# A change to a kernel

A Trainium2 kernel in raw Bass for eight cores. Each change is traced through the code before it is run; then its result is given, and at the end why.

## The inputs

From the reference program:

~~~python
kernel_name = 'mk_recurrent_d1_jaxref_1024_1282f0'
~~~

The reference program's inputs, by name, type and shape, before any split over the cores:

~~~text
L0_attn_hidden: float32 [16, 2048, 1024]
L0_attn_norm1_w: float32 [1024]
L0_attn_norm2_w: float32 [1024]
L0_attn_g_wq: float32 [1024, 1024]
L0_attn_g_kv_down: float32 [1024, 256]
L0_attn_g_k_up: float32 [256, 256]
L0_attn_g_v_up: float32 [256, 256]
L0_attn_g_wo: float32 [1024, 1024]
L0_attn_l_wq: float32 [1024, 1024]
L0_attn_l_wk: float32 [1024, 256]
L0_attn_l_wv: float32 [1024, 256]
L0_attn_l_wo: float32 [1024, 1024]
L0_ffn_W_fc: float32 [4096, 1024]
L0_ffn_b_fc: float32 [4096]
L0_ffn_A_fc: float32 [16, 1024]
L0_ffn_B_fc: float32 [4096, 16]
L0_ffn_W_proj: float32 [1024, 4096]
L0_ffn_b_proj: float32 [1024]
L0_ffn_A_proj: float32 [16, 4096]
L0_ffn_B_proj: float32 [1024, 16]
~~~

## The kernel

This version passes the check below. Parts that the changes do not touch are left out, as marked.

~~~python
import math
import numpy as np
import concourse.bass as bass
import concourse.mybir as mybir
from concourse.bass_utils import run_bass_kernel_spmd
F32 = mybir.dt.float32
F16 = mybir.dt.float16
BF16 = mybir.dt.bfloat16
I32 = mybir.dt.int32
AF = mybir.ActivationFunctionType
ALU = mybir.AluOpType
AXX = mybir.AxisListType.X
D = 1024
LAT = 256
T = 2048
NSEQ = 2
F = 4096
PI = math.pi
TWO_PI = 2.0 * math.pi
EPS_LN = 1e-5
EPS_RMS = 1e-6
BASES = (1000000.0, 10000.0)
MAGIC = 12582912.0
ACT_COMBO_SET = 6
ACT_TRIG_SET = 9
ACT_GELU_SET = 10
ACT_SILU_SET = 18
CALLS = [(0, 0), (1, 0), (0, 1), (1, 1)]
UNITS = [(s, a, sp) for s, a in CALLS for sp in range(4)]
# ... lines 30 to 46 left out
CORES = list(range(-1, 17))
EMPTY = {-1: 64, 16: 24}
STEPS = {c: 8 * len(steps(*UNITS[c][1:])) if 0 <= c < 16 else 0 for c in CORES}
PACE = {c: 3 if STEPS[c] == 24 else 1 for c in CORES}
TICKS = {c: STEPS[c] * PACE[c] or EMPTY[c] for c in CORES}
T0, N0 = {}, {}
_t = _n = 0
for _c in CORES:
# ... lines 55 to 57 left out
T_END, N_STEPS = _t + 12, _n
STEP, TICK = [], []
for _c in range(16):
    _bl = steps(*UNITS[_c][1:])
    for _p in range(8):
        for _i, (_parts, _tri) in enumerate(_bl):
            TICK.append(T0[_c] + PACE[_c] * (len(STEP) - N0[_c]))
            STEP.append((_c, _p, _parts, _tri, _i == 0, _i == len(_bl) - 1))
STEP_AT = {_t: _n for _n, _t in enumerate(TICK)}
MASKS = [0]
for _s in STEP:
    MASKS.append(MASKS[-1] + (1 if _s[3] else 0))
PAIR_END = [_n for _n, _s in enumerate(STEP) if _s[5]]
def width(n):
    parts = STEP[n][2]
    return min(p[1] for p in parts), max(p[2] for p in parts)
V_TICK, VALUES = [], {}
for _n, _s in enumerate(STEP):
    _t = TICK[_n] + 2 * PACE[_s[0]]
    if _n > 0:
        _t = max(_t, V_TICK[-1] + (4 if _s[4] else 0))
    while len(VALUES.get(_t, [])) >= 2:
        _t += 1
    V_TICK.append(_t)
    VALUES.setdefault(_t, []).append(_n)
N_PT = 8
N_Q = 64
QUANT = {7: 10, 8: 5, 9: 6, 10: 7, 11: 6, 12: 7, 13: 6, 14: 6, 15: 11}
CHUNKS = {-1: [(0, _c) for _c in range(8)], 0: [(0, _c) for _c in range(8, 12)],
          1: [(0, _c) for _c in range(12, 16)], 2: [(1, _c) for _c in range(8)],
          3: [(1, _c) for _c in range(8, 16)]}
def piece_cost(kind, u):
    if kind in ("lat", "q", "o"):
        return [512] * 8
    if kind == "kv":
        return [256] * (4 if UNITS[u][1] == 0 else 16)
    if kind == "kt":
        return [128] * 2
    if kind in ("sc1", "sc2"):
        return [128]
    return [128] * 8
def project_pieces(u):
    lat = [("lat", u, lc) for lc in range(2)] if UNITS[u][1] == 0 else []
    tiles = [[("q", u, t, 0), ("q", u, t, 1), ("kv", u, t)] for t in range(4)]
    turns = [[("qt", u, t), ("kt", u, t)] for t in range(4)]
    return lat, tiles, turns
# ... lines 104 to 110 left out
        lat, p, x = project_pieces(c + 1)
# ... lines 112 to 128 left out
        q0 = sum(QUANT[k] for k in QUANT if k < c)
        extra = extra + [[("cor", q0 + i, 0), ("cor", q0 + i, 1)] for i in range(QUANT[c])]
    out, done = [], 0
    for i, pc in enumerate(seq):
        out.append(pc)
        while done < len(extra) and (done + 1) * (len(seq) - lead - tail) <= (i + 1 - lead) * len(extra):
            out += extra[done]
            done += 1
    return out
SLOT, FIRST, DONE = {}, {}, {}
FILL, ORDER = {}, []
EMIT = {}
X_TICK = {}
for _c in CORES:
    FILL[_c] = pieces(_c)
    _costs = [(pc, piece_cost(pc[0], pc[1])) for pc in FILL[_c]]
    _total = sum(sum(k) for _, k in _costs)
    _room = TICKS[_c] - (5 if TICKS[_c] > 32 else 8)
    _spent, _tick = 0, T0[_c]
    for pc, ks in _costs:
        SLOT[pc] = len(SLOT)
        ORDER.append(pc)
        early = T0[_c]
        if pc[0] in ("qt", "kt"):
            early = DONE[("kv",) + pc[1:]] + 7
        elif pc[0] == "o":
            early = V_TICK[N0[_c] - 1 if _c < 16 else N_STEPS - 1] + 4
        elif pc[0] == "st":
            early = DONE[("o",) + pc[1:] + (1,)] + 3
        elif pc[0] == "xt" and _c == -1:
# ... lines 159 to 167 left out
        if pc[0] in ("lat", "q") and pc[1] not in X_TICK:
# ... lines 169 to 171 left out
            else:
                X_TICK[_u] = T0[_u - 2] + 4
            early = max(early, X_TICK[_u] + 3)
        if SLOT[pc] >= 2:
            early = max(early, DONE[ORDER[SLOT[pc] - 2]] + 1)
        for k in ks:
            while _tick < early or (_c >= 0 and _spent > (_tick - T0[_c] + 1) * _total / _room):
                _tick += 1
            FIRST.setdefault(pc, _tick)
            EMIT.setdefault(_tick, []).append(pc)
            _spent += k
        DONE[pc] = _tick
def fbank(pc):
    return 6 + SLOT[pc] % 2
def fcount(pc):
    return SLOT[pc] // 2
AGENDA = {e: {} for e in ("DVE", "ACT", "POOL", "SP")}
def at(engine, tick, *item):
    AGENDA[engine].setdefault(tick, []).append(item)
for _P, _e in enumerate(PAIR_END):
    _t = V_TICK[_e]
    at("ACT", _t + 1, "ln", _P)
    at("ACT", _t + 1, "ex", _P)
    at("DVE", _t + 2, "mul", _P)
for _n, _s in enumerate(STEP):
    if _s[3]:
        at("POOL", TICK[_n] + 1, "mask", _n)
_last = -3
for _k in [k for c in sorted(CHUNKS) for k in CHUNKS[c]]:
    _t = max(_last + 3, FIRST[("xt",) + _k] - 7)
# ... lines 202 to 217 left out
for _i in range(N_W2):
    _t = T0[3] + 7 * _i
# ... lines 220 to 223 left out
for _i in range(64):
    _t = _m0 + (_m1 - _m0) * _i // 64
    at("SP", _t, "mx_load", _i)
    at("DVE", _t + 1, "mx", _i)
N_LORA = 7
for _i in range(N_LORA):
    _t = T0[7] + 8 + 10 * _i
# ... lines 231 to 233 left out
for _i in range(4):
    at("SP", T0[15] + 2 + 8 * _i, "f_load", _i)
at("POOL", DONE[("o", 7, 3, 1)] + 1, "wo2")
for _i in range(N_Q):
    _t = FIRST[("cor", _i, 0)]
    at("SP", _t - 8, "q_load", _i)
    at("ACT", _t - 4, "q_round", _i)
    at("POOL", _t - 3, "q_int", _i, 0)
    at("POOL", _t - 2, "q_int", _i, 1)
    at("SP", DONE[("cor", _i, 1)] + 2, "q_store", _i)
for _u in range(1, 16):
    at("SP", X_TICK[_u], "x_turn", _u)
for pc in SLOT:
    _d = DONE[pc]
    if pc[0] in ("lat", "cor"):
        at("ACT", _d + 1, *pc)
    elif pc[0] in ("q", "qt", "kt", "lt", "sc1", "sc2"):
        at("DVE", _d + 1, *pc)
    elif pc[0] in ("xt", "st"):
# ... lines 253 to 266 left out
            if UNITS[pc[1]][1] == 0:
                at("ACT", _d + 2, "r2", pc[1], pc[2])
            at("SP", _d + 2, "st", pc[1], pc[2])
URGENT = {"mul": 0, "ln": 0, "ex": 0, "mask": 0, "ln_a": 1.5}
def agenda(engine, tick):
    return sorted(AGENDA[engine].get(tick, []), key=lambda it: URGENT.get(it[0], 1 if it in SLOT else 2))
class Count:
    def __init__(self, sem):
        self.sem, self.n = sem, 0
    def up(self, ins):
        ins.then_inc(self.sem, 1)
        self.n += 1
def build_program():
    nc = bass.Bass("TRN2", target_bir_lowering=False)
    def inp(name, shape):
        return nc.dram_tensor(name, shape, F32, kind="ExternalInput").ap()
# ... lines 283 to 292 left out
    out = nc.dram_tensor("out", [NSEQ, T, D], F32, kind="ExternalOutput").ap()
    def scratch(name, shape):
        return nc.dram_tensor(name, shape, BF16, kind="Internal").ap()
# ... lines 296 to 301 left out
    NCOL = 106368
    arena = nc.alloc_sbuf_tensor("arena", [128, NCOL], BF16)
    top = [0]
    def take(ncols, dtype=BF16, rows=(0, 128), dims=None):
        off = top[0]
        top[0] = off + ncols
        assert top[0] <= NCOL, top[0]
        ap = arena[rows[0]:rows[1], off:off + ncols]
        if dtype != BF16:
            ap = ap.bitcast(dtype)
        if dims is not None:
            kw = {f"f{i}": d for i, d in enumerate(dims)}
            ap = ap.rearrange(f"p ({' '.join(kw)}) -> p {' '.join(kw)}", **kw)
        return ap
    id_bf, id_f16, id_f32, ones_bf = take(128), take(128, F16), take(256, F32), take(64)
# ... lines 317 to 330 left out
    xnf.append(take(4096, dims=(4, 8, 128)))
# ... lines 332 to 341 left out
    vb.append(take(4096, dims=(16, 2, 128)))
# ... lines 343 to 358 left out
    r_end = top[0]
    top[0] = r_off
    ltmp, lstg = take(2048, F32), take(1024)
    top[0] = r_off
    mxb = [take(2048, F32) for _ in range(2)]
    top[0] = r_off
    qwi = [take(2048, F32) for _ in range(2)]
    qw_i = take(1024)
    assert top[0] <= r_end
    top[0] = r_end
    qw_o = [take(1024) for _ in range(2)]
    r_end = top[0]
    bT_fc, a_fc = take(4096, rows=(0, 16)), take(1024, rows=(0, 16))
    top[0] = r_end
    a_pj, bT_pj = take(4096, rows=(32, 48)), take(1024, rows=(32, 48))
    top[0] = r_end
    wst, wtmp = take(1024), take(2048, F32)
    top[0] = s_off
    st_q = take(16384, F32, dims=(8, 1024))
    top[0] = v_off
    st_d, st_k, st_v = take(4096, F32, dims=(8, 256)), take(1024, F32, dims=(2, 256)), take(1024, F32, dims=(2, 256))
    top[0] = A0
# ... lines 381 to 383 left out
    top[0] = P0
# ... lines 385 to 387 left out
    top[0] = k1_off
# ... lines 389 to 395 left out
    ps = nc.alloc_psum_tensor("ps", [128, 4096], F32)
    ps16 = ps[:].bitcast(F16)
    psbf = ps[:].bitcast(BF16)
    def bank(i):
        return ps[:, 512 * i:512 * (i + 1)]
    def sem(name):
        return nc.alloc_semaphore(name=name)
    def sems(name, n):
        return [nc.alloc_semaphore(name=f"{name}{i}") for i in range(n)]
# ... lines 405 to 413 left out
    qw_in, qy_set, qi_set, qw_st = sems("qw_in", 2), sem("qy_set"), sem("qi_set"), sems("qw_st", 2)
    tT_st = sems("tT_st", 2)
    x_in, ln_ss, ln_rstd = sems("x_in", 2), sem("ln_ss"), sem("ln_rstd")
    xn_set, rms_ss, r1_set, xn_st = sem("xn_set"), sem("rms_ss"), sem("r1_set"), sems("xn_st", 2)
    fl_ps, fl_ev = sems("fl_ps", 2), sems("fl_ev", 2)
    xnf_in, ss_set, rs_set, nrm_set, trn_set, rope_set = (
        sems("xnf_in", 2), sem("ss_set"), sem("rs_set"), sem("nrm_set"), sem("trn_set"), sem("rope_set"))
    cos_set = sem("cos_set")
    qk_ps, exp_set, msk_set, pv_ps = sem("qk_ps"), sem("exp_set"), sem("msk_set"), sem("pv_ps")
# ... lines 423 to 428 left out
    N_POOL, N_DVE = 5, 5
    N_PAIR = len(PAIR_END)
    def load_table(s, set_id):
        s.add_instruction(mybir.InstLoadActFuncSet(
            name=nc.get_next_instruction_name(), act_func_set_id=set_id, ins=[], outs=[]))
    def tile(u, t):
        s, a, sp = UNITS[u]
        return 4 * u + t, s, 4 * sp + t, 16 * s + 4 * sp + t
    turns = [pc for pc in SLOT if pc[0] in ("xt", "st")]
    def turn_no(pc):
        return turns.index(pc)
    def turned_in(pc):
        return xnf[0][:, pc[2]] if pc[0] == "xt" and pc[1] == 0 and pc[2] < 4 else tT[turn_no(pc) % 2]
# ... lines 442 to 455 left out
    def w_rows(w, k):
        return w[128 * k:128 * (k + 1), :]
    def quant_tile(w, i):
        if i < 32:
            return w[0][128 * i:128 * (i + 1), :]
        j = i - 32
        return w[1][128 * (j // 4):128 * (j // 4 + 1), 1024 * (j % 4):1024 * (j % 4 + 1)]
    def pe_program(t):
        def free(pc):
            if fcount(pc) > 0:
                t.wait_ge(fl_ev[SLOT[pc] % 2], fcount(pc))
        def full(pc, i):
            i.then_inc(fl_ps[SLOT[pc] % 2], 1)
        def input_in(u):
            if u == 0:
                for k in (2, 3):
                    pc = ("xt", 0, k)
                    t.wait_ge(fl_ev[SLOT[pc] % 2], fcount(pc) + 1)
            else:
                t.wait_ge(xnf_in[u % 2], 16 * ((u + 1) // 2))
        def lat(pc):
            _, u, lc = pc
            if lc == 0:
                input_in(u)
            if u == 0 and lc == 0:
                t.wait_ge(w1_set, 11)
            free(pc)
            for k in range(8):
                i = t.matmul(bank(fbank(pc)), kvd[:, k, 128 * lc:128 * (lc + 1)], xnf[u % 2][:, :, k, :],
                             start=(k == 0), stop=(k == 7))
                if k == 7:
                    full(pc, i)
                yield
# ... lines 489 to 501 left out
        def keyval(pc):
# ... lines 503 to 505 left out
            b = bank(fbank(pc))
            if UNITS[u][1] == 0:
                for lc in range(2):
                    t.wait_ge(fl_ev[SLOT[("lat", u, lc)] % 2], fcount(("lat", u, lc)) + 1)
                for j, w in enumerate((kup, vup)):
                    for lc in range(2):
                        i = t.matmul(b[:, 256 * j:256 * (j + 1)], latf[:, lc, cols], w[:, lc, :],
# ... lines 513 to 553 left out
        def lora_turn(pc):
            j = pc[1]
            c0 = 1024 * fbank(pc)
            t.wait_ge(l_set, 1 if j < 4 else 2)
            free(pc)
            for k in range(8):
                i = t.transpose(psbf[0:16, c0 + 128 * k:c0 + 128 * (k + 1)],
                                lstg[:, 16 * (8 * j + k):16 * (8 * j + k + 1)], id_bf)
                if k == 7:
                    full(pc, i)
                yield
# ... lines 565 to 577 left out
        def correct(pc):
            _, i, half = pc
            if half == 0:
                t.wait_ge(qi_set, 2 * i + 1)
                if i == 0:
                    t.wait_ge(l_set, N_LORA)
                    t.wait_ge(lt_set, 5)
            else:
                t.wait_ge(qi_set, 2 * i + 2)
            free(pc)
            b = bank(fbank(pc))
            for j in range(4):
                k = 4 * half + j
                t.matmul(b[:, 128 * j:128 * (j + 1)], qw_i[:, 128 * k:128 * (k + 1)], id_bf, start=(j == 0), stop=False)
                yield
            for j in range(4):
                k = 4 * half + j
# ... lines 595 to 606 left out
        def turn_rows(pc):
# ... lines 608 to 612 left out
            else:
                o = ("o",) + pc[1:] + (1,)
                src = s1b[tile(pc[1], pc[2])[0] % 2]
                t.wait_ge(fl_ev[SLOT[o] % 2], fcount(o) + 1)
            free(pc)
            for k in range(8):
                i = t.transpose(psbf[:, c0 + 128 * k:c0 + 128 * (k + 1)], src[:, 128 * k:128 * (k + 1)], id_bf)
# ... lines 620 to 625 left out
        def spare(c):
            for pc in FILL[c]:
                for _ in kinds[pc[0]](pc):
                    yield
        def scores(n):
            u, p, parts, tri, first, last = STEP[n]
            if n == N0[u]:
                for pc in (("qt", u, 3), ("kt", u, 3), ("kv", u, 3)):
                    t.wait_ge(fl_ev[SLOT[pc] % 2], fcount(pc) + 1)
            if n >= 2:
                t.wait_ge(exp_set, n - 1)
            for kc, s0, s1, q0 in parts:
                for h in range(2):
                    i = t.matmul(bank(2 * (n % 2) + h)[:, s0:s1],
                                 k1f[u // 4 % 2][64 * h:64 * h + 64, p // 4, 128 * kc:128 * (kc + 1)],
                                 q1f[u % 2][64 * h:64 * h + 64, p, q0:q0 + s1 - s0], start=True, stop=True)
            i.then_inc(qk_ps, 1)
        def values(n):
            u, p, parts, tri, first, last = STEP[n]
            if tri:
                t.wait_ge(msk_set, MASKS[n] + 1)
            else:
                t.wait_ge(exp_set, n + 1)
            if first and 8 * u + p > 0:
                t.wait_ge(mul_set, 8 * u + p)
            for j, (kc, s0, s1, q0) in enumerate(parts):
                for h in range(2):
                    t.matmul(bank(4)[64 * h:64 * h + 64, q0:q0 + s1 - s0],
                             vb[u // 4 % 2][:, kc, p // 4, 64 * h:64 * h + 64], ptb[n % N_PT][:, h, s0:s1],
                             start=(first and j == 0), stop=(last and j == len(parts) - 1))
            sums = [(s0, s1, q0) for _, s0, s1, q0 in parts]
            if all(q0 == s0 for s0, s1, q0 in sums):
                s0, s1 = width(n)
                sums = [(s0, s1, s0)]
            for j, (s0, s1, q0) in enumerate(sums):
                for h in range(2):
                    i = t.matmul(bank(5)[64 * h:64 * h + 64, q0:q0 + s1 - s0], ones_bf, ptb[n % N_PT][:, h, s0:s1],
                                 start=(first and j == 0), stop=(last and j == len(sums) - 1))
            i.then_inc(pv_ps, 1)
# ... lines 665 to 679 left out
        for sp in range(8):
            t.wait_ge(fx_in[sp % 2], 16 * (sp // 2 + 1))
            for fk in range(32):
                n = 32 * sp + fk
                if sp == 0 and fk % 8 == 0:
                    t.wait_ge(wfc_in[fk // 8], 16)
                if sp == 0 and fk == 0:
                    t.wait_ge(mul_set, N_PAIR)
                if n >= 4:
                    t.wait_ge(gl_set, n - 3)
                for k in range(8):
                    i = t.matmul(bank(fk % 4), wfcT[:, fk, k, :], fx[sp % 2][:, :, k, :],
# ... lines 692 to 706 left out
    def act_program(s_):
        seq = Count(act_seq)
        def rsqrt(src, tmp, dst, n, eps, done):
            seq.up(s_.activation(tmp, src, AF.Ln, scale=1.0 / n, bias=eps))
            s_.wait_ge(act_seq, seq.n)
            s_.activation(dst, tmp, AF.Exp, scale=-0.5).then_inc(done, 1)
        def exponent(n):
            q0, q1 = width(n)
            s_.wait_ge(qk_ps, n + 1)
            if n >= N_PT:
                s_.wait_ge(pv_ps, n - N_PT + 1)
            s_.activation(ptb[n % N_PT][:, :, q0:q1],
                          ps[:, 1024 * (n % 2):1024 * (n % 2 + 1)].rearrange("p (h q) -> p h q", h=2)[:, :, q0:q1],
                          AF.Exp, scale=0.125).then_inc(exp_set, 1)
        def item(kind, *arg):
            if kind == "ln":
                P = arg[0]
# ... lines 724 to 730 left out
            elif kind == "lat":
                u, lc = arg
                pc = ("lat", u, lc)
                b = SLOT[pc] % 2
                s_.wait_ge(fl_ps[b], fcount(pc) + 1)
                if lc == 0 and u > 0:
                    last = ("kv", u - 1, 3)
                    s_.wait_ge(fl_ps[SLOT[last] % 2], fcount(last) + 1)
                s_.activation(latf[:, lc, :], bank(fbank(pc)), AF.Copy).then_inc(fl_ev[b], 1)
            elif kind == "norm_r":
                n = 4 * arg[0] + arg[1]
# ... lines 742 to 791 left out
            elif kind == "cor":
                i, half = arg
                wi = i // 32
                pc = ("cor", i, half)
                b = SLOT[pc] % 2
                s_.wait_ge(fl_ps[b], fcount(pc) + 1)
                if half == 0 and i >= 2:
                    s_.wait_ge(qw_st[i % 2], 16 * (i // 2))
                s_.activation(qw_o[i % 2][:, 512 * half:512 * (half + 1)], bank(fbank(pc)), AF.Copy,
                              scale=scl[:, 2 * wi:2 * wi + 1]).then_inc(fl_ev[b], 1)
            else:
                raise AssertionError(kind)
# ... lines 804 to 824 left out
        for tick in range(T0[16] + TICKS[16], T_END):
            for it in agenda("ACT", tick):
                item(*it)
        s_.wait_ge(b_in, 32)
        last = ("o", 15, 3, 1)
        s_.wait_ge(mul_set, N_PAIR)
        s_.wait_ge(fl_ps[SLOT[last] % 2], fcount(last) + 1)
        for sp in range(8):
            load_table(s_, ACT_GELU_SET)
            for fk in range(32):
                n = 32 * sp + fk
                s_.wait_ge(fc_ps, n + 1)
                if fk == 0 and sp > 0:
                    s_.wait_ge(pj_ps, 8 * sp)
                s_.activation(h2[:, fk, :], bank(fk % 4), AF.Gelu, bias=bfc[:, fk:fk + 1]).then_inc(gl_set, 1)
            load_table(s_, ACT_SILU_SET)
            for tci in range(4):
# ... lines 842 to 844 left out
    def dve_program(v):
        seq = Count(dve_seq)
        def follow(ins):
            seq.up(ins)
            v.wait_ge(dve_seq, seq.n)
        def rope_angles():
            v.wait_ge(inv_set, 1)
            v.wait_ge(pool_const, N_POOL)
            angles(v, 0, follow)
        squares = []
        def squares_free(sem_, value):
            if squares:
                v.wait_ge(*squares.pop())
            squares.append((sem_, value))
        def permuted(dst, src, col):
            src6 = src.rearrange("p (a b c d e) -> p a b c d e", a=2, b=2, c=4, d=32, e=2)
            dst6 = dst.rearrange("p (a c b e d) -> p a c b e d", a=2, c=4, b=2, e=2, d=32)
            for a in range(2):
                for b in range(2):
                    i = v.tensor_scalar(dst6[:, a, :, b], src6[:, a, b].transpose([0, 1, 3, 2]), col, None, ALU.mult)
            return i
        def halves(ap):
            return ap.rearrange("p (h i two) -> p h two i", two=2, i=32)
        def heads(ap):
            return ap.rearrange("p (h two i) -> p h two i", two=2, i=32)
# ... lines 870 to 887 left out
        def w2(i):
            k = i % 8
            v.wait_ge(w2_in, 16 * (i + 1) if i < 8 else 16 * (8 + 2 * (i - 7)))
            if i > 0:
                v.wait_ge(w2_st, 16 * i)
            col = n12[:, 8 + k:9 + k]
            if i < 8:
                permuted(wst, wtmp, col).then_inc(w2_set, 1)
            else:
                v.tensor_scalar(wst[:, 0:256].rearrange("p (h two i) -> p h two i", two=2, i=32),
                                halves(wtmp[:, 0:256]), col, None, ALU.mult)
                v.tensor_scalar(wst[:, 256:512], wtmp[:, 256:512], col, None, ALU.mult).then_inc(w2_set, 1)
        def maximum(i):
            b, wi = i % 2, i // 32
            v.wait_ge(mx_in[b], 16 * (i // 2 + 1))
            v.tensor_reduce(lncol[:, 20 + b:21 + b], mxb[b], AXX, ALU.max,
                            apply_absolute_value=True).then_inc(mx_free, 1)
            v.wait_ge(mx_free, i + 1)
            mx = lncol[:, 16 + wi:17 + wi]
            if i % 32 == 0:
                v.tensor_copy(mx, lncol[:, 20 + b:21 + b]).then_inc(mx_set, 1)
            else:
                v.wait_ge(mx_set, i)
                v.tensor_tensor(mx, mx, lncol[:, 20 + b:21 + b], ALU.max).then_inc(mx_set, 1)
# ... lines 912 to 924 left out
        def item(kind, *arg):
            pc = (kind,) + arg
            if pc in SLOT:
                b = SLOT[pc] % 2
                v.wait_ge(fl_ps[b], fcount(pc) + 1)
                src = bank(fbank(pc))
                c0 = 1024 * fbank(pc)
            if kind == "mul":
                P = arg[0]
                u, pr = P // 8, P % 8
                v.wait_ge(rec_set, P + 1)
                if u >= 2 and pr == 0:
                    old = ("o", u - 2, 3, 1)
                    v.wait_ge(fl_ps[SLOT[old] % 2], fcount(old) + 1)
                v.tensor_tensor(attn_m[u % 2][:, pr, :], bank(4), rec, ALU.mult).then_inc(mul_set, 1)
            elif kind in ("q", "kv"):
                n, s, c, m = tile(arg[0], arg[1])
                a = UNITS[arg[0]][1]
                rcol = (r1b if a == 0 else r2b)[:, m:m + 1]
                if kind == "q":
                    if arg[2] == 0:
                        v.wait_ge(r1_set if a == 0 else r2_set, m + 1)
                    v.tensor_scalar(qk[n % 2][:, 512 * arg[2]:512 * (arg[2] + 1)], src, rcol, None,
                                    ALU.mult).then_inc(fl_ev[b], 1)
                else:
                    u = arg[0]
                    v.tensor_scalar(qk[n % 2][:, 1024:1280], src[:, 0:256], rcol, None, ALU.mult)
                    if u >= 8 and u % 4 == 0 and arg[1] == 0:
                        v.wait_ge(pv_ps, N0[u - 4])
                    v.tensor_scalar(vb[u // 4 % 2][:, c], src[:, 256:512].rearrange("p (a x) -> p a x", a=2), rcol,
                                    None, ALU.mult).then_inc(fl_ev[b], 1)
            elif kind == "norm_a":
                n = 4 * arg[0] + arg[1]
                kv = ("kv",) + arg
                v.wait_ge(fl_ev[SLOT[kv] % 2], fcount(kv) + 1)
                squares_free(ss_set, n + 1)
                follow(v.tensor_tensor(sqj[:, 0:1280], qk[n % 2], qk[n % 2], ALU.mult))
                v.tensor_reduce(lnc[n % 2][:, 0:20], sqj[:, 0:1280].rearrange("p (h i) -> p h i", i=64), AXX,
# ... lines 963 to 972 left out
            elif kind == "turn":
# ... lines 974 to 985 left out
                i.then_inc(trn_set, 1)
                if n >= 2:
                    old = ("kt", (n - 2) // 4, (n - 2) % 4)
                    v.wait_ge(fl_ps[SLOT[old] % 2], fcount(old) + 1)
                cosb = tab[a][0][:, c, :].unsqueeze(1).broadcast_to([128, 40, 32])
                v.tensor_tensor(qkr[n % 2].rearrange("p (h i) -> p h i", i=32), qkn.rearrange("p (h i) -> p h i", i=32),
                                cosb, ALU.mult).then_inc(cos_set, 1)
# ... lines 993 to 1003 left out
            elif kind == "kt":
# ... lines 1005 to 1008 left out
                v.tensor_copy(k1f[u // 4 % 2][:, :, 128 * c:128 * (c + 1)],
                              ps16[:, c0:c0 + 256].rearrange("p (a q) -> p a q", a=2)).then_inc(fl_ev[b], 1)
            elif kind == "o":
                u, t_, half = arg
                n, s, c, m = tile(u, t_)
                if half == 0:
                    v.wait_ge(ld_in[n % 2], 16 * (n // 2 + 1))
                    if n >= 2:
                        v.wait_ge(s_st[n % 2], 16 * (n // 2))
                    old = ("st", (n - 2) // 4, (n - 2) % 4)
                    if old in SLOT:
                        v.wait_ge(fl_ps[SLOT[old] % 2], fcount(old) + 1)
                cols = slice(512 * half, 512 * (half + 1))
                v.scalar_tensor_tensor(s1b[n % 2][:, cols], src, 1.0, ld[n % 2][:, cols], ALU.bypass,
                                       ALU.add).then_inc(fl_ev[b], 1)
                if half == 1 and UNITS[u][1] == 0:
                    v.wait_ge(fl_ev[b], fcount(pc) + 1)
                    if m >= 2:
                        v.wait_ge(r2_set, m - 1)
# ... lines 1028 to 1041 left out
            elif kind == "ln_b":
# ... lines 1043 to 1045 left out
                if m >= 2:
                    v.wait_ge(xn_st[m % 2], 16 * (m // 2))
                    old = ("xt", (m - 2) // 16, (m - 2) % 16)
                    v.wait_ge(fl_ps[SLOT[old] % 2], fcount(old) + 1)
                v.tensor_scalar(xt[m % 2], xb[m % 2], st[:, 1:2], st[:, 4:5], ALU.add, ALU.mult).then_inc(xn_set, 1)
                v.tensor_scalar(st[:, 5:6], st[:, 2:3], st[:, 4:5], st[:, 4:5], ALU.mult, ALU.mult).then_inc(rms_ss, 1)
            elif kind == "w1":
# ... lines 1053 to 1095 left out
        for tick in range(T_END):
# ... lines 1097 to 1118 left out
    def pool_program(p):
        def wo_load(w, done):
            for gp in range(2):
                for h in range(2):
                    r0 = 512 * gp + 256 * h
                    p.dma_start(out=wo[64 * h:64 * h + 64, 4 * gp:4 * gp + 4, :],
                                in_=w[r0:r0 + 256, :].rearrange("(k r) n -> r k n", k=4)).then_inc(done, 16)
        def item(kind, *arg):
            if kind == "mask":
                n = arg[0]
                tri = STEP[n][3]
                p.wait_ge(exp_set, n + 1)
                for j, (which, col) in enumerate(tri):
                    ap = ptb[n % N_PT][:, :, col:col + 128]
                    if which == "c":
                        i = p.affine_select(out=ap, in_=ap, pattern=[[0, 2], [1, 128]], compare_op=ALU.is_ge, fill=0.0,
                                            base=0, channel_multiplier=-1)
                    else:
                        i = p.affine_select(out=ap, in_=ap, pattern=[[0, 2], [-1, 128]], compare_op=ALU.is_ge,
                                            fill=0.0, base=-1, channel_multiplier=1)
                i.then_inc(msk_set, 1)
            elif kind == "q_int":
                i, half = arg
                p.wait_ge(qy_set, i + 1)
                if i > 0:
                    old = ("cor", i - 1, half)
                    p.wait_ge(fl_ps[SLOT[old] % 2], fcount(old) + 1)
                cols = slice(512 * half, 512 * (half + 1))
                p.tensor_scalar(qw_i[:, cols], qwi[i % 2][:, cols], MAGIC, None, ALU.subtract).then_inc(qi_set, 1)
            elif kind == "wo1":
                p.wait_ge(sin_set, 4)
                wo_load(g_wo, wo1_in)
            elif kind == "wo2":
                old = ("o", 7, 3, 1)
                p.wait_ge(fl_ps[SLOT[old] % 2], fcount(old) + 1)
                wo_load(l_wo, wo2_in)
            else:
                raise AssertionError(kind)
# ... lines 1157 to 1169 left out
        def follow(ins):
            seq.up(ins)
            p.wait_ge(pool_seq, seq.n)
        angles(p, 1, follow)
        for tick in range(T_END):
# ... lines 1175 to 1195 left out
    def sp_program(q):
        def fx_load(sp):
            if sp >= 2:
                q.wait_ge(fc_ps, 32 * (sp - 1))
            q.dma_start(out=fx[sp % 2].rearrange("p t k q -> p t (k q)"),
                        in_=xnT[4 * sp:4 * sp + 4].rearrange("t p n -> p t n")).then_inc(fx_in[sp % 2], 16)
        def wfc_load(j):
            q.dma_start(out=wfcT[:, 8 * j:8 * j + 8].rearrange("p t k q -> p t (k q)"),
                        in_=wqT[8 * j:8 * j + 8].rearrange("t p n -> p t n")).then_inc(wfc_in[j], 16)
        def item(kind, *arg):
# ... lines 1206 to 1220 left out
            elif kind == "turn_store":
                pc = arg
                j = turn_no(pc)
                b = SLOT[pc] % 2
                q.wait_ge(fl_ev[b], fcount(pc) + 1)
                dst = xnT[16 * pc[1] + pc[2]] if pc[0] == "xt" else s1T[tile(pc[1], pc[2])[3]]
                if 2 <= j < 6:
                    q.wait_ge(tT_st[j % 2], 16 * (j // 2))
                q.dma_start(out=dst, in_=turned_in(pc).rearrange("p k q -> p (k q)")).then_inc(tT_st[j % 2], 16)
            elif kind == "x_turn":
# ... lines 1231 to 1238 left out
                    q.wait_ge(w1_set, 11)
                if u >= 2:
                    last = ("kv", u - 2, 3)
                    q.wait_ge(fl_ps[SLOT[last] % 2], fcount(last) + 1)
                q.dma_start(out=xnf[u % 2].rearrange("p t k q -> p t (k q)"),
                            in_=src[m:m + 4].rearrange("t p n -> p t n")).then_inc(xnf_in[u % 2], 16)
            elif kind == "ld":
                u, t_ = arg
                n, s, c, m = tile(u, t_)
                src = xnd if UNITS[u][1] == 0 else s1d
                if n >= 2:
                    old = ("o", (n - 2) // 4, (n - 2) % 4, 1)
                    q.wait_ge(fl_ev[SLOT[old] % 2], fcount(old) + 1)
                q.dma_start(out=ld[n % 2], in_=src[128 * m:128 * (m + 1), :]).then_inc(ld_in[n % 2], 16)
            elif kind == "st":
                u, t_ = arg
                n, s, c, m = tile(u, t_)
                for half in range(2):
                    pc = ("o", u, t_, half)
                    q.wait_ge(fl_ev[SLOT[pc] % 2], fcount(pc) + 1)
                dst = s1d if UNITS[u][1] == 0 else sdd
                q.dma_start(out=dst[128 * m:128 * (m + 1), :], in_=s1b[n % 2]).then_inc(s_st[n % 2], 16)
            elif kind == "w2_load":
# ... lines 1262 to 1275 left out
                    q.dma_start(out=w2d[128 * (i - 8):128 * (i - 7), 1024:1536], in_=wst[:, 0:512]).then_inc(w2_st, 16)
            elif kind == "wq2":
                last = ("kv", 7, 3)
                q.wait_ge(fl_ps[SLOT[last] % 2], fcount(last) + 1)
                q.wait_ge(w2_st, 16 * N_W2)
                w3 = w2d.rearrange("(k p) n -> p k n", k=8)
                q.dma_start(out=wq, in_=w3[:, :, 0:1024]).then_inc(wq2_in, 16)
# ... lines 1283 to 1308 left out
            elif kind == "q_load":
# ... lines 1310 to 1314 left out
                if i >= 2:
                    q.wait_ge(qi_set, 2 * (i - 1))
                q.dma_start(out=qwi[i % 2], in_=quant_tile((W_fc, W_pj), i)).then_inc(qw_in[i % 2], 16)
            elif kind == "q_store":
                i = arg[0]
                for half in range(2):
                    cor = ("cor", i, half)
                    q.wait_ge(fl_ev[SLOT[cor] % 2], fcount(cor) + 1)
                q.dma_start(out=wqT[i], in_=qw_o[i % 2]).then_inc(qw_st[i % 2], 16)
            elif kind == "f_load":
                j = arg[0]
                last = ("kv", 15, 3)
                q.wait_ge(fl_ps[SLOT[last] % 2], fcount(last) + 1)
                if j < 2:
                    for b in range(2):
                        q.wait_ge(qw_st[b], 16 * (4 * j + 4))
                    wfc_load(j)
                elif j == 2:
                    q.wait_ge(pv_ps, N0[12])
                    fx_load(0)
                else:
# ... lines 1336 to 1340 left out
        for tick in range(T_END):
# ... lines 1342 to 1345 left out
            q.wait_ge(qw_st[b], 16 * 32)
        q.wait_ge(mul_set, N_PAIR)
        last = ("o", 15, 3, 1)
        q.wait_ge(fl_ps[SLOT[last] % 2], fcount(last) + 1)
        for j in range(2, 4):
            wfc_load(j)
        for j in range(2):
# ... lines 1353 to 1363 left out
_INPUT_MAP = [
# ... lines 1365 to 1389 left out
~~~

## The check

Each version is built for the chip and then run in the instruction-level simulator with its race detector on. The run must end, and the outputs must be finite and agree with the reference within bounds. A version can fail by a data race, a semaphore race, a deadlock, NaN or inf, wrong values, a read of memory that it has not written, or a refusal by the build. The simulator fills memory that was never written with NaN and refuses most reads of bytes that still belong to an earlier tile.

## Change 1, to the kernel above

~~~diff
--- before.py
+++ after.py
@@ -75,7 +75,7 @@
 for _n, _s in enumerate(STEP):
     _t = TICK[_n] + 2 * PACE[_s[0]]
     if _n > 0:
-        _t = max(_t, V_TICK[-1] + (4 if _s[4] else 0))
+        _t = max(_t, V_TICK[-1] + (5 if _s[4] else 0))
     while len(VALUES.get(_t, [])) >= 2:
         _t += 1
     V_TICK.append(_t)
@@ -135,8 +135,10 @@
             out += extra[done]
             done += 1
     return out
+FOUR = (-1, 0, 4) + tuple(range(8, 17))
 SLOT, FIRST, DONE = {}, {}, {}
-FILL, ORDER = {}, []
+FILL, LATEST = {}, {}
+AFTER_STEPS, AFTER_PIECES = {}, {}
 EMIT = {}
 X_TICK = {}
 for _c in CORES:
@@ -146,13 +148,17 @@
     _room = TICKS[_c] - (5 if TICKS[_c] > 32 else 8)
     _spent, _tick = 0, T0[_c]
     for pc, ks in _costs:
-        SLOT[pc] = len(SLOT)
-        ORDER.append(pc)
+        _bank = min((6, 7, 2, 3) if _c in FOUR else (6, 7), key=lambda b: LATEST[b][1] if b in LATEST else -1)
+        _before = LATEST[_bank][0] if _bank in LATEST else None
+        SLOT[pc] = (_bank, SLOT[_before][1] + 1 if _before else 0)
+        LATEST[_bank] = (pc, len(SLOT))
+        if _bank < 4 and _c > 0 and _c - 1 not in FOUR and (_c, _bank) not in AFTER_STEPS.values():
+            AFTER_STEPS[pc] = (_c, _bank)
         early = T0[_c]
         if pc[0] in ("qt", "kt"):
             early = DONE[("kv",) + pc[1:]] + 7
         elif pc[0] == "o":
-            early = V_TICK[N0[_c] - 1 if _c < 16 else N_STEPS - 1] + 4
+            early = V_TICK[N0[_c] - 1 if _c < 16 else N_STEPS - 1] + 5
         elif pc[0] == "st":
             early = DONE[("o",) + pc[1:] + (1,)] + 3
         elif pc[0] == "xt" and _c == -1:
@@ -172,8 +178,8 @@
             else:
                 X_TICK[_u] = T0[_u - 2] + 4
             early = max(early, X_TICK[_u] + 3)
-        if SLOT[pc] >= 2:
-            early = max(early, DONE[ORDER[SLOT[pc] - 2]] + 1)
+        if _before:
+            early = max(early, DONE[_before] + 1)
         for k in ks:
             while _tick < early or (_c >= 0 and _spent > (_tick - T0[_c] + 1) * _total / _room):
                 _tick += 1
@@ -181,10 +187,16 @@
             EMIT.setdefault(_tick, []).append(pc)
             _spent += k
         DONE[pc] = _tick
+    if _c in FOUR and _c + 1 not in FOUR and _c < 16:
+        AFTER_PIECES[N0[_c + 1] + 1 - N0[_c + 1] % 2] = [LATEST[b][0] for b in (2, 3)]
 def fbank(pc):
-    return 6 + SLOT[pc] % 2
+    return SLOT[pc][0]
+def fsem(pc):
+    return (6, 7, 2, 3).index(SLOT[pc][0])
 def fcount(pc):
-    return SLOT[pc] // 2
+    return SLOT[pc][1]
+def score_pair(n):
+    return n % 2 if STEP[n][0] not in FOUR else 0
 AGENDA = {e: {} for e in ("DVE", "ACT", "POOL", "SP")}
 def at(engine, tick, *item):
     AGENDA[engine].setdefault(tick, []).append(item)
@@ -192,7 +204,7 @@
     _t = V_TICK[_e]
     at("ACT", _t + 1, "ln", _P)
     at("ACT", _t + 1, "ex", _P)
-    at("DVE", _t + 2, "mul", _P)
+    at("DVE", _t + 3, "mul", _P)
 for _n, _s in enumerate(STEP):
     if _s[3]:
         at("POOL", TICK[_n] + 1, "mask", _n)
@@ -236,10 +248,10 @@
 at("POOL", DONE[("o", 7, 3, 1)] + 1, "wo2")
 for _i in range(N_Q):
     _t = FIRST[("cor", _i, 0)]
-    at("SP", _t - 8, "q_load", _i)
-    at("ACT", _t - 4, "q_round", _i)
-    at("POOL", _t - 3, "q_int", _i, 0)
-    at("POOL", _t - 2, "q_int", _i, 1)
+    at("SP", _t - 11, "q_load", _i)
+    at("ACT", _t - 6, "q_round", _i)
+    at("POOL", _t - 5, "q_int", _i, 0)
+    at("POOL", _t - 4, "q_int", _i, 1)
     at("SP", DONE[("cor", _i, 1)] + 2, "q_store", _i)
 for _u in range(1, 16):
     at("SP", X_TICK[_u], "x_turn", _u)
@@ -267,9 +279,9 @@
             if UNITS[pc[1]][1] == 0:
                 at("ACT", _d + 2, "r2", pc[1], pc[2])
             at("SP", _d + 2, "st", pc[1], pc[2])
-URGENT = {"mul": 0, "ln": 0, "ex": 0, "mask": 0, "ln_a": 1.5}
+URGENT = {"mul": 1, "ln": 1, "ex": 1, "mask": 1, "ln_a": 2}
 def agenda(engine, tick):
-    return sorted(AGENDA[engine].get(tick, []), key=lambda it: URGENT.get(it[0], 1 if it in SLOT else 2))
+    return sorted(AGENDA[engine].get(tick, []), key=lambda it: URGENT.get(it[0], 0 if it in SLOT else 3))
 class Count:
     def __init__(self, sem):
         self.sem, self.n = sem, 0
@@ -363,8 +375,8 @@
     mxb = [take(2048, F32) for _ in range(2)]
     top[0] = r_off
     qwi = [take(2048, F32) for _ in range(2)]
-    qw_i = take(1024)
-    assert top[0] <= r_end
+    qw_i = [take(1024) for _ in range(2)]
+    assert top[0] <= r_end - 2048
     top[0] = r_end
     qw_o = [take(1024) for _ in range(2)]
     r_end = top[0]
@@ -415,7 +427,7 @@
     tT_st = sems("tT_st", 2)
     x_in, ln_ss, ln_rstd = sems("x_in", 2), sem("ln_ss"), sem("ln_rstd")
     xn_set, rms_ss, r1_set, xn_st = sem("xn_set"), sem("rms_ss"), sem("r1_set"), sems("xn_st", 2)
-    fl_ps, fl_ev = sems("fl_ps", 2), sems("fl_ev", 2)
+    fl_ps, fl_ev = sems("fl_ps", 4), sems("fl_ev", 4)
     xnf_in, ss_set, rs_set, nrm_set, trn_set, rope_set = (
         sems("xnf_in", 2), sem("ss_set"), sem("rs_set"), sem("nrm_set"), sem("trn_set"), sem("rope_set"))
     cos_set = sem("cos_set")
@@ -463,14 +475,16 @@
     def pe_program(t):
         def free(pc):
             if fcount(pc) > 0:
-                t.wait_ge(fl_ev[SLOT[pc] % 2], fcount(pc))
+                t.wait_ge(fl_ev[fsem(pc)], fcount(pc))
+            if pc in AFTER_STEPS:
+                t.wait_ge(exp_set, N0[AFTER_STEPS[pc][0]])
         def full(pc, i):
-            i.then_inc(fl_ps[SLOT[pc] % 2], 1)
+            i.then_inc(fl_ps[fsem(pc)], 1)
         def input_in(u):
             if u == 0:
-                for k in (2, 3):
+                for k in range(4):
                     pc = ("xt", 0, k)
-                    t.wait_ge(fl_ev[SLOT[pc] % 2], fcount(pc) + 1)
+                    t.wait_ge(fl_ev[fsem(pc)], fcount(pc) + 1)
             else:
                 t.wait_ge(xnf_in[u % 2], 16 * ((u + 1) // 2))
         def lat(pc):
@@ -506,7 +520,7 @@
             b = bank(fbank(pc))
             if UNITS[u][1] == 0:
                 for lc in range(2):
-                    t.wait_ge(fl_ev[SLOT[("lat", u, lc)] % 2], fcount(("lat", u, lc)) + 1)
+                    t.wait_ge(fl_ev[fsem(("lat", u, lc))], fcount(("lat", u, lc)) + 1)
                 for j, w in enumerate((kup, vup)):
                     for lc in range(2):
                         i = t.matmul(b[:, 256 * j:256 * (j + 1)], latf[:, lc, cols], w[:, lc, :],
@@ -588,7 +602,7 @@
             b = bank(fbank(pc))
             for j in range(4):
                 k = 4 * half + j
-                t.matmul(b[:, 128 * j:128 * (j + 1)], qw_i[:, 128 * k:128 * (k + 1)], id_bf, start=(j == 0), stop=False)
+                t.matmul(b[:, 128 * j:128 * (j + 1)], qw_i[i % 2][:, 128 * k:128 * (k + 1)], id_bf, start=(j == 0), stop=False)
                 yield
             for j in range(4):
                 k = 4 * half + j
@@ -613,7 +627,7 @@
             else:
                 o = ("o",) + pc[1:] + (1,)
                 src = s1b[tile(pc[1], pc[2])[0] % 2]
-                t.wait_ge(fl_ev[SLOT[o] % 2], fcount(o) + 1)
+                t.wait_ge(fl_ev[fsem(o)], fcount(o) + 1)
             free(pc)
             for k in range(8):
                 i = t.transpose(psbf[:, c0 + 128 * k:c0 + 128 * (k + 1)], src[:, 128 * k:128 * (k + 1)], id_bf)
@@ -630,13 +644,19 @@
         def scores(n):
             u, p, parts, tri, first, last = STEP[n]
             if n == N0[u]:
-                for pc in (("qt", u, 3), ("kt", u, 3), ("kv", u, 3)):
-                    t.wait_ge(fl_ev[SLOT[pc] % 2], fcount(pc) + 1)
-            if n >= 2:
-                t.wait_ge(exp_set, n - 1)
+                last = {}
+                for pc in [(kind, u, tci) for tci in range(4) for kind in ("kv", "qt", "kt")]:
+                    last[fsem(pc)] = max(last.get(fsem(pc), 0), fcount(pc) + 1)
+                for b in last:
+                    t.wait_ge(fl_ev[b], last[b])
+            before = n - 1 if score_pair(n) == score_pair(max(n - 1, 0)) else n - 2
+            if before >= 0:
+                t.wait_ge(exp_set, before + 1)
+            for pc in AFTER_PIECES.get(n, []):
+                t.wait_ge(fl_ev[fsem(pc)], fcount(pc) + 1)
             for kc, s0, s1, q0 in parts:
                 for h in range(2):
-                    i = t.matmul(bank(2 * (n % 2) + h)[:, s0:s1],
+                    i = t.matmul(bank(2 * score_pair(n) + h)[:, s0:s1],
                                  k1f[u // 4 % 2][64 * h:64 * h + 64, p // 4, 128 * kc:128 * (kc + 1)],
                                  q1f[u % 2][64 * h:64 * h + 64, p, q0:q0 + s1 - s0], start=True, stop=True)
             i.then_inc(qk_ps, 1)
@@ -685,6 +705,8 @@
                     t.wait_ge(wfc_in[fk // 8], 16)
                 if sp == 0 and fk == 0:
                     t.wait_ge(mul_set, N_PAIR)
+                    for b in LATEST:
+                        t.wait_ge(fl_ev[fsem(LATEST[b][0])], fcount(LATEST[b][0]) + 1)
                 if n >= 4:
                     t.wait_ge(gl_set, n - 3)
                 for k in range(8):
@@ -712,11 +734,12 @@
             s_.activation(dst, tmp, AF.Exp, scale=-0.5).then_inc(done, 1)
         def exponent(n):
             q0, q1 = width(n)
+            j = score_pair(n)
             s_.wait_ge(qk_ps, n + 1)
             if n >= N_PT:
                 s_.wait_ge(pv_ps, n - N_PT + 1)
             s_.activation(ptb[n % N_PT][:, :, q0:q1],
-                          ps[:, 1024 * (n % 2):1024 * (n % 2 + 1)].rearrange("p (h q) -> p h q", h=2)[:, :, q0:q1],
+                          ps[:, 1024 * j:1024 * (j + 1)].rearrange("p (h q) -> p h q", h=2)[:, :, q0:q1],
                           AF.Exp, scale=0.125).then_inc(exp_set, 1)
         def item(kind, *arg):
             if kind == "ln":
@@ -731,11 +754,11 @@
             elif kind == "lat":
                 u, lc = arg
                 pc = ("lat", u, lc)
-                b = SLOT[pc] % 2
+                b = fsem(pc)
                 s_.wait_ge(fl_ps[b], fcount(pc) + 1)
                 if lc == 0 and u > 0:
                     last = ("kv", u - 1, 3)
-                    s_.wait_ge(fl_ps[SLOT[last] % 2], fcount(last) + 1)
+                    s_.wait_ge(fl_ps[fsem(last)], fcount(last) + 1)
                 s_.activation(latf[:, lc, :], bank(fbank(pc)), AF.Copy).then_inc(fl_ev[b], 1)
             elif kind == "norm_r":
                 n = 4 * arg[0] + arg[1]
@@ -793,7 +816,7 @@
                 i, half = arg
                 wi = i // 32
                 pc = ("cor", i, half)
-                b = SLOT[pc] % 2
+                b = fsem(pc)
                 s_.wait_ge(fl_ps[b], fcount(pc) + 1)
                 if half == 0 and i >= 2:
                     s_.wait_ge(qw_st[i % 2], 16 * (i // 2))
@@ -828,7 +851,7 @@
         s_.wait_ge(b_in, 32)
         last = ("o", 15, 3, 1)
         s_.wait_ge(mul_set, N_PAIR)
-        s_.wait_ge(fl_ps[SLOT[last] % 2], fcount(last) + 1)
+        s_.wait_ge(fl_ps[fsem(last)], fcount(last) + 1)
         for sp in range(8):
             load_table(s_, ACT_GELU_SET)
             for fk in range(32):
@@ -925,7 +948,7 @@
         def item(kind, *arg):
             pc = (kind,) + arg
             if pc in SLOT:
-                b = SLOT[pc] % 2
+                b = fsem(pc)
                 v.wait_ge(fl_ps[b], fcount(pc) + 1)
                 src = bank(fbank(pc))
                 c0 = 1024 * fbank(pc)
@@ -935,7 +958,7 @@
                 v.wait_ge(rec_set, P + 1)
                 if u >= 2 and pr == 0:
                     old = ("o", u - 2, 3, 1)
-                    v.wait_ge(fl_ps[SLOT[old] % 2], fcount(old) + 1)
+                    v.wait_ge(fl_ps[fsem(old)], fcount(old) + 1)
                 v.tensor_tensor(attn_m[u % 2][:, pr, :], bank(4), rec, ALU.mult).then_inc(mul_set, 1)
             elif kind in ("q", "kv"):
                 n, s, c, m = tile(arg[0], arg[1])
@@ -956,7 +979,7 @@
             elif kind == "norm_a":
                 n = 4 * arg[0] + arg[1]
                 kv = ("kv",) + arg
-                v.wait_ge(fl_ev[SLOT[kv] % 2], fcount(kv) + 1)
+                v.wait_ge(fl_ev[fsem(kv)], fcount(kv) + 1)
                 squares_free(ss_set, n + 1)
                 follow(v.tensor_tensor(sqj[:, 0:1280], qk[n % 2], qk[n % 2], ALU.mult))
                 v.tensor_reduce(lnc[n % 2][:, 0:20], sqj[:, 0:1280].rearrange("p (h i) -> p h i", i=64), AXX,
@@ -986,7 +1009,7 @@
                 i.then_inc(trn_set, 1)
                 if n >= 2:
                     old = ("kt", (n - 2) // 4, (n - 2) % 4)
-                    v.wait_ge(fl_ps[SLOT[old] % 2], fcount(old) + 1)
+                    v.wait_ge(fl_ps[fsem(old)], fcount(old) + 1)
                 cosb = tab[a][0][:, c, :].unsqueeze(1).broadcast_to([128, 40, 32])
                 v.tensor_tensor(qkr[n % 2].rearrange("p (h i) -> p h i", i=32), qkn.rearrange("p (h i) -> p h i", i=32),
                                 cosb, ALU.mult).then_inc(cos_set, 1)
@@ -1017,7 +1040,7 @@
                         v.wait_ge(s_st[n % 2], 16 * (n // 2))
                     old = ("st", (n - 2) // 4, (n - 2) % 4)
                     if old in SLOT:
-                        v.wait_ge(fl_ps[SLOT[old] % 2], fcount(old) + 1)
+                        v.wait_ge(fl_ps[fsem(old)], fcount(old) + 1)
                 cols = slice(512 * half, 512 * (half + 1))
                 v.scalar_tensor_tensor(s1b[n % 2][:, cols], src, 1.0, ld[n % 2][:, cols], ALU.bypass,
                                        ALU.add).then_inc(fl_ev[b], 1)
@@ -1046,7 +1069,7 @@
                 if m >= 2:
                     v.wait_ge(xn_st[m % 2], 16 * (m // 2))
                     old = ("xt", (m - 2) // 16, (m - 2) % 16)
-                    v.wait_ge(fl_ps[SLOT[old] % 2], fcount(old) + 1)
+                    v.wait_ge(fl_ps[fsem(old)], fcount(old) + 1)
                 v.tensor_scalar(xt[m % 2], xb[m % 2], st[:, 1:2], st[:, 4:5], ALU.add, ALU.mult).then_inc(xn_set, 1)
                 v.tensor_scalar(st[:, 5:6], st[:, 2:3], st[:, 4:5], st[:, 4:5], ALU.mult, ALU.mult).then_inc(rms_ss, 1)
             elif kind == "w1":
@@ -1140,17 +1163,17 @@
             elif kind == "q_int":
                 i, half = arg
                 p.wait_ge(qy_set, i + 1)
-                if i > 0:
-                    old = ("cor", i - 1, half)
-                    p.wait_ge(fl_ps[SLOT[old] % 2], fcount(old) + 1)
+                if i > 1:
+                    old = ("cor", i - 2, half)
+                    p.wait_ge(fl_ps[fsem(old)], fcount(old) + 1)
                 cols = slice(512 * half, 512 * (half + 1))
-                p.tensor_scalar(qw_i[:, cols], qwi[i % 2][:, cols], MAGIC, None, ALU.subtract).then_inc(qi_set, 1)
+                p.tensor_scalar(qw_i[i % 2][:, cols], qwi[i % 2][:, cols], MAGIC, None, ALU.subtract).then_inc(qi_set, 1)
             elif kind == "wo1":
                 p.wait_ge(sin_set, 4)
                 wo_load(g_wo, wo1_in)
             elif kind == "wo2":
                 old = ("o", 7, 3, 1)
-                p.wait_ge(fl_ps[SLOT[old] % 2], fcount(old) + 1)
+                p.wait_ge(fl_ps[fsem(old)], fcount(old) + 1)
                 wo_load(l_wo, wo2_in)
             else:
                 raise AssertionError(kind)
@@ -1221,7 +1244,7 @@
             elif kind == "turn_store":
                 pc = arg
                 j = turn_no(pc)
-                b = SLOT[pc] % 2
+                b = fsem(pc)
                 q.wait_ge(fl_ev[b], fcount(pc) + 1)
                 dst = xnT[16 * pc[1] + pc[2]] if pc[0] == "xt" else s1T[tile(pc[1], pc[2])[3]]
                 if 2 <= j < 6:
@@ -1239,7 +1262,7 @@
                     q.wait_ge(w1_set, 11)
                 if u >= 2:
                     last = ("kv", u - 2, 3)
-                    q.wait_ge(fl_ps[SLOT[last] % 2], fcount(last) + 1)
+                    q.wait_ge(fl_ps[fsem(last)], fcount(last) + 1)
                 q.dma_start(out=xnf[u % 2].rearrange("p t k q -> p t (k q)"),
                             in_=src[m:m + 4].rearrange("t p n -> p t n")).then_inc(xnf_in[u % 2], 16)
             elif kind == "ld":
@@ -1248,14 +1271,14 @@
                 src = xnd if UNITS[u][1] == 0 else s1d
                 if n >= 2:
                     old = ("o", (n - 2) // 4, (n - 2) % 4, 1)
-                    q.wait_ge(fl_ev[SLOT[old] % 2], fcount(old) + 1)
+                    q.wait_ge(fl_ev[fsem(old)], fcount(old) + 1)
                 q.dma_start(out=ld[n % 2], in_=src[128 * m:128 * (m + 1), :]).then_inc(ld_in[n % 2], 16)
             elif kind == "st":
                 u, t_ = arg
                 n, s, c, m = tile(u, t_)
                 for half in range(2):
                     pc = ("o", u, t_, half)
-                    q.wait_ge(fl_ev[SLOT[pc] % 2], fcount(pc) + 1)
+                    q.wait_ge(fl_ev[fsem(pc)], fcount(pc) + 1)
                 dst = s1d if UNITS[u][1] == 0 else sdd
                 q.dma_start(out=dst[128 * m:128 * (m + 1), :], in_=s1b[n % 2]).then_inc(s_st[n % 2], 16)
             elif kind == "w2_load":
@@ -1276,7 +1299,7 @@
                     q.dma_start(out=w2d[128 * (i - 8):128 * (i - 7), 1024:1536], in_=wst[:, 0:512]).then_inc(w2_st, 16)
             elif kind == "wq2":
                 last = ("kv", 7, 3)
-                q.wait_ge(fl_ps[SLOT[last] % 2], fcount(last) + 1)
+                q.wait_ge(fl_ps[fsem(last)], fcount(last) + 1)
                 q.wait_ge(w2_st, 16 * N_W2)
                 w3 = w2d.rearrange("(k p) n -> p k n", k=8)
                 q.dma_start(out=wq, in_=w3[:, :, 0:1024]).then_inc(wq2_in, 16)
@@ -1319,12 +1342,12 @@
                 i = arg[0]
                 for half in range(2):
                     cor = ("cor", i, half)
-                    q.wait_ge(fl_ev[SLOT[cor] % 2], fcount(cor) + 1)
+                    q.wait_ge(fl_ev[fsem(cor)], fcount(cor) + 1)
                 q.dma_start(out=wqT[i], in_=qw_o[i % 2]).then_inc(qw_st[i % 2], 16)
             elif kind == "f_load":
                 j = arg[0]
                 last = ("kv", 15, 3)
-                q.wait_ge(fl_ps[SLOT[last] % 2], fcount(last) + 1)
+                q.wait_ge(fl_ps[fsem(last)], fcount(last) + 1)
                 if j < 2:
                     for b in range(2):
                         q.wait_ge(qw_st[b], 16 * (4 * j + 4))
@@ -1346,7 +1369,7 @@
             q.wait_ge(qw_st[b], 16 * 32)
         q.wait_ge(mul_set, N_PAIR)
         last = ("o", 15, 3, 1)
-        q.wait_ge(fl_ps[SLOT[last] % 2], fcount(last) + 1)
+        q.wait_ge(fl_ps[fsem(last)], fcount(last) + 1)
         for j in range(2, 4):
             wfc_load(j)
         for j in range(2):
~~~

### Trace

1. The hunks, in order.
- `V_TICK`: the gap before a pair's first values step goes from 4 to 5 ticks.
- `FOUR`, `LATEST`, `AFTER_STEPS`, `AFTER_PIECES`: fill pieces may use PSUM banks 6, 7, 2, 3 in the listed cores. `SLOT` becomes (bank, count).
- "o" pieces start at V_TICK + 5. The previous piece of the same bank replaces `ORDER[SLOT - 2]`.
- `fsem`, `score_pair`: new helpers. Scores use pair 0 only in FOUR cores.
- "mul" moves to V+3; q_load, q_round and q_int move earlier; URGENT puts pieces first.
- `qw_i` becomes two buffers; the assert is tightened by 2048 columns.
- `fl_ps`, `fl_ev` become four semaphores each.
- PE: `free` gains an exp_set wait, `input_in` waits for k = 0..3, and scores waits are rewritten. The MLP start waits for the last evacuation of each bank.
- ACT, DVE, POOL, SP: `SLOT[...] % 2` becomes `fsem(...)`; q_int waits for cor i-2.

2. Banks 2 and 3 going from steps to pieces. Could a piece overwrite scores that are still unread? On entering core 4 or 8 the first piece on each of banks 2 and 3 lands in `AFTER_STEPS`. `free` then runs `t.wait_ge(exp_set, N0[...])`, so every earlier exponent has read its scores. Core 0 follows -1, where no scores exist. Closed by that wait.

3. Banks 2 and 3 going from pieces to steps. N0 is a multiple of 8, so core 1's first odd step is N0[1]+1 and `AFTER_PIECES` has that key. It waits on `fl_ev` of the latest piece in banks 2 and 3. Step N0[1] is on pair 0, as is its predecessor in core 0, so `before = n - 1`. N0[1]+1 is the first on pair 1, and its bank is covered by the pieces wait. On entering core 4 or 8, n = N0 is even and n-1 was on pair 1, so `before = n - 2`, the last user of pair 0. These orders hold.

4. Per-bank counts. `SLOT[pc] = (_bank, previous + 1)`, and each bank has its own `fl_ev`. A piece in a bank cannot fill before the previous one is evacuated (`free`), so increments from ACT and DVE on one semaphore stay in sequence. No mixing is found.

5. q_int with two buffers. `qw_i[i % 2]` is rewritten after `fl_ps` of cor i-2, same half, so the PE has read it. q_load's `qi_set >= 2*(i-1)` covers q_int(i-2) of both halves. The neighbours of the second buffer in the arena are in lines left out; the assert bounds it.

6. The first hunk against the ring of `N_PT = 8` probability buffers. Question: does the extra tick still let values keep pace with scores? Body of `steps` is left out, but sizes follow from printed lines. A step's scores for one head fit one 512-column bank (`bank(2 * score_pair(n) + h)[:, s0:s1]`). For a causal 512-query span, the diagonal chunks need 512 + 384 + 256 + 128 = 1280 columns, so three steps. That fits `PACE` treating 24 = 8 x 3 specially and cores 0 and 4 (sp = 0) being in FOUR. Core 1 (a = 0, sp = 1) adds four full chunks, so seven steps per pair, 56 steps, pace 1.

7. Run `V_TICK` for core 1, with ticks counted from T0[1] and local step k at tick k. Core 0's last step is at tick -3 with pace 3, so its value is at -3 + 6 = 3.
- Old gap 4. k=0: max(2, 3+4) = 7. At two per tick: 7, 7, 8, 8, 9, 9, 10. Pair 1 starts at 14, pair 2 at 21. The period is 7, equal to the score rate, and a pair's first value is always at k + 7.
- New gap 5. k=0: 8, then 8, 9, 9, 10, 10, 11. Pair 1 (k=7) starts at 11+5 = 16 and ends at 19. Pair 2 (k=14) starts at 24. Pair 3 (k=21) starts at 32. Pair 7 (k=49) starts at 64. The period is 8 ticks for 7 scores, so the lag grows by one each pair.

8. What bounds the lag? `exponent(n)` has `s_.wait_ge(pv_ps, n - N_PT + 1)`: it needs values(n-8). `scores(n)` in a core outside FOUR has `before = n - 2` and `t.wait_ge(exp_set, before + 1)`. So scores(k+10) needs exponent(k+8), which needs values(k). On the PE values(k) must therefore come before scores(k+10).
- Old: values at tick k+7, scores at k+10; always in time.
- New, pair 0: values(0) at 8, scores(10) at 10. Pair 1: values(7) at 16, scores(17) at 17. Pair 2: values(14) at 24, scores(24) at 24, dependent on order inside the tick. Pair 3: values(21) at 32, scores(31) at 31. Here the scores come first.

9. Follow pair 3. At local tick 31 the PE waits in scores(31) for `exp_set` to count exponent(29). ACT waits in exponent(29) for `pv_ps` to count values(21). Values(21) is in `VALUES` at tick 32, behind the blocked PE instruction. The Trainium skill's architecture page says each engine has its own instruction stream and synchronizes through semaphores; the PSUM page says TensorE matmuls start and complete in program order. Nothing else increments `pv_ps`. The cycle is closed. The PE tick loop is in lines left out; `STEP_AT` and `VALUES` are keyed by tick for it, and one whole tick separates the two, so the order inside a tick does not matter.

10. Could the limit of two per tick, or the tail of core 0, rescue it? Even with no carried lag, each pair after the first takes 3 + 5 = 8 ticks against 7 score ticks, so eight pairs pass the slack. Core 5 (also sp = 1) repeats this. Cores 2 and 3, with longer pairs, would recover, but are reached later.

11. Other places. The mul move to V+3 against the next first values at V+5 is in order on DVE. URGENT with pieces first waits on PE work of the earlier tick. The final waits on `LATEST` cover banks 2 and 3 before the MLP matmuls reuse them. No fault is found there.

12. Weighing: bank handovers and the doubled buffer close by their waits. The one-tick larger gap makes values fall behind in seven-step pairs until the eight-buffer ring blocks PE and ACT on each other, on every schedule. The forecast is a hang in core 1; the remaining doubt is the unseen body of `steps` and the PE loop.

Verdict before the run: it deadlocks (chance of passing: 12 in 100).

### Result

The version deadlocked.

~~~text
DeadlockException: Deadlock detected!
simulate(): machine quiescent with 5 timeline(s) still parked — deadlock:
  Core 0: ACT waits for PE, PE waits for ACT.
  Core 0: ACT is stuck at I-18411 (EventSemaphore, just before kernel.py:741): pv_ps (Sem168) is 38 and must be >= 39. PE I-1094 (Matmult, kernel.py:682) would add 1, but comes 12 instructions after I-1082, where PE is stuck; 729 more instructions would add to it.
  Core 0: PE is stuck at I-1082 (EventSemaphore, just before kernel.py:659): exp_set (Sem166) is 46 and must be >= 47. ACT I-18412 (Activation, kernel.py:741) would add 1, but comes 1 instruction after I-18411, where ACT is stuck; 721 more instructions would add to it.
  Core 0: PL is stuck at I-27147 (EventSemaphore, just before kernel.py:1157): exp_set (Sem166) is 46 and must be >= 50. ACT I-18412 (Activation, kernel.py:741) would add 1, but comes 1 instruction after I-18411, where ACT is stuck; 721 more instructions would add to it.
  Core 0: DVE is stuck at I-23400 (EventSemaphore, just before kernel.py:1045): fl_ps0 (Sem149) is 22 and must be >= 23. PE I-1122 (Matmult, kernel.py:563) would add 1, but comes 40 instructions after I-1082, where PE is stuck; 206 more instructions would add to it.
  Core 0: SP is stuck at I-28852 (EventSemaphore, just before kernel.py:1283): fl_ev0 (Sem153) is 22 and must be >= 23. ACT I-18584 (Activation, kernel.py:762) would add 1, but comes 173 instructions after I-18411, where ACT is stuck; 206 more instructions would add to it.
~~~

## Trying a fix

Steps 7 to 9 found this fault. With N0[1] = 24, `exp_set` >= 47 is scores(48), k = 24; `pv_ps` >= 39 is exponent(46) needing values(38), k = 14. Step 8's tick-24 tie locks, one pair before its pick. Gap 4 restores the period of 7; mul at V+3 still precedes V+4.

~~~diff
--- before.py
+++ after.py
@@ -76,5 +76,5 @@
     _t = TICK[_n] + 2 * PACE[_s[0]]
     if _n > 0:
-        _t = max(_t, V_TICK[-1] + (5 if _s[4] else 0))
+        _t = max(_t, V_TICK[-1] + (4 if _s[4] else 0))
     while len(VALUES.get(_t, [])) >= 2:
         _t += 1
~~~

Core 1 again places each pair's first values at k+7, three ticks before scores(k+10), and core 5 likewise. In cores 8 to 15 scores wait for `before = n - 1`, but their likely pace of 3 leaves ample room. The delayed mul at V+3 has one tick before values at V+4 need it. Remaining doubt: the left-out loops, and a race or misplaced wait in the four-bank pieces that the early deadlock hid. Chance of passing: 82 in 100.

The patched version passed the check.

The pass confirms that the fifth tick set off the deadlock. The patch cures it by undoing that one line in every core, so the extra tick between `mul` at V+3 and a pair's first values is given up; the bank sharing, `fsem` and doubled `qw_i` stay. The pace of cores 8 to 15 remains a guess at left-out lines. The patched version was not run on a chip.

## Why change 1 failed

The deciding rule is in the code's waits: `pv_ps, n - N_PT + 1` and `before = n - 2` together require values(k) ahead of scores(k+10) in the PE stream. The PSUM page of the Trainium skill gives TensorE matmuls program order, so a later values step cannot pass a blocked scores step. Before the change, the gap of 4 kept the period equal to the score rate. A chip would hang too: both waits are real semaphore waits.

The trace in hindsight. Steps 7 to 9 decided it: the 8-tick period against 7 and the eight-buffer ring are the real cause.

Step 9 is false in where it stops: "At local tick 31 the PE waits in scores(31)". The PE already stands in scores(24) at local tick 24, with ACT in exponent(22). Step 8 had left that tie open; the result settles that scores precede values within the tick.

Step 6 inferred seven steps from the left-out `steps`. The counts support it: the awaited values step is local 14, a pair's first, and POOL's 50 means mask step 49, local 25, the fifth step of pair 3, after four full ones. The PE tick loop was also unseen. The failing run never reached core 5, so its repeat of the fault there was not shown; the patched version got through both cores.

To carry over. When a hand-built issue schedule gains a tick per group, compare the group's new period with its producer's rate, and carry the accumulated lag up to the depth of the buffer ring that ties the two engines together.
